# A change to a kernel

A Trainium2 kernel in raw Bass. Each change is traced through the code before it is run; then its result is given, and at the end why.

## The inputs

The reference program's inputs, by name, type and shape:

~~~text
x: float32 [16, 512, 256]
adj: int32 [16, 512, 512]
L0_gnn_Wq: float32 [256, 256]
L0_gnn_Wk: float32 [256, 256]
L0_gnn_Wv: float32 [256, 256]
L0_gnn_Wg: float32 [256, 512]
L0_gnn_bg: float32 [256]
L0_ffn_router_w: float32 [256, 8]
L0_ffn_Wg: float32 [8, 256, 512]
L0_ffn_Wu: float32 [8, 256, 512]
L0_ffn_Wd: float32 [8, 512, 256]
L0_ffn_Sg: float32 [256, 512]
L0_ffn_Su: float32 [256, 512]
L0_ffn_Sd: float32 [512, 256]
~~~

## The kernel

This version passes the check below. Parts that the changes do not touch are left out, as marked.

~~~python
from collections import namedtuple
from contextlib import ExitStack
import concourse.bass as bass
from concourse import mybir
P = 128
F32 = mybir.dt.float32
F32R = mybir.dt.float32r
BF16 = mybir.dt.bfloat16
I32 = mybir.dt.int32
U32 = mybir.dt.uint32
U16 = mybir.dt.uint16
ALU = mybir.AluOpType
ACT = mybir.ActivationFunctionType
AX_X = mybir.AxisListType.X
LN_EPS = 1e-5
MASKED = -1e30
BLOCK = 512
XW = 256 + 4
UNIT_AT = {"L0": 0, "M0": 1, "Q1": 2, "K1": 4, "V0": 6, "V1": 8, "C0": 10, "C1": 11, "R0": 12, "Z0": 14, "Z1": 15, "Z2": 16,
           "Z3": 17, "P0": 18, "P1": 19, "Q0": 22, "K0": 24, "X0": 29, "X1": 30}
HALVES = "QKV"
ACT_AT = {"exp": 5}
DVE_AT = {"choose": 3, "mark": 4, "weigh": 6, "place": 14, "stat": 12, "var": 12, "bias0": 4, "bias1": 16, "gate": (17, 19),
          "x1": (18, 20), "stat2": (19, 21), "var2": 23}
POOL_AT = {"diff": 8, "x1": 10, "rstd": 12, "xn": 13, "rstd2": 24, "xn2": 25}
SCATTER_AT = {16 + j: j for j in range(8)}
SEAM_BANKS = {"L0": 5, "M0": 5, "C0": 4, "C1": 5, "R0": 4, "Z0": 5, "Z1": 4, "Z2": 5, "Z3": 4, "X0": 5, "X1": 4}
LAST_BANKS = {"L0": 5, "M0": 4, "R0": 5}
SEAM_HEAD = 4
SEAM_BEHIND = {"M0": "L0", "C1": "M0", "R0": "C0", "Z0": "C1", "Z1": "R0", "Z2": "Z0", "Z3": "Z1", "X0": "Z2", "X1": "Z3"}
LAST_BEHIND = {"L0": "X0", "M0": "X1", "R0": "L0"}
SEAM_RANKS = 14
SHARED_AT = {21: 0, 24: 1, 27: 2}
FIRST_HIGH, FIRST_LOW = 24, 26
COUNT, SPLIT, TABLES, HALF_TABLES = 7, 8, 9, 10
# ... lines 36 to 54 left out
def attention_phase(nc, sems, held, banks, x, adj, wqkv, wgate, bg, router_w, xn_dram, x1_dram, xt2_dram, xg_dram,
                    ident, msum, xn2, xs, idx, s_scat, region):
    NB, N, D = x.shape
    NT = N // P
    NH = 8
    DK = D // NH
    KF = D // P
    HPT = P // DK
    SCALE = float(DK) ** -0.5
    E = router_w.shape[1]
    TURN = 3
    EXP = 1
    EVAC = 4
    PV = 12
    BACK = 21
    RING = 8
    GRP = 4
    TB_ = 2 * GRP
    HALF = 2 * P
    POS = NH * NT
    if True:
        def sb(name, shape, dt=F32):
            return held.enter_context(nc.sbuf_tensor(name, shape, dt))
        def sem(name):
            return sems.enter_context(nc.semaphore(name))
        S = banks[0:2]
        T = banks[2:4]
        C = banks[4]
        G = banks[5:8]
        QH, QL, KH, KL = range(4)
        SR = 3 * DK
# ... lines 86 to 105 left out
        c_tok = sb("c_tok", [P, NT, D])
        ct_h = sb("ct_h", [P, KF, N], F32R)
        ct_l = sb("ct_l", [P, KF, N], F32R)
        z = sb("z", [P, NT, D])
        diff = sb("diff", [P, NT, D])
        x1 = sb("x1", [P, NT, D])
        xs_meta = f32(xs[:, :, D:XW])
        wg_h = sb("wg_h", [P, 2 * KF, D], F32R)
        wg_l = sb("wg_l", [P, 2 * KF, D], F32R)
        bgt = sb("bgt", [P, D])
        bgh = sb("bgh", [P, D], F32R)
        bg2 = sb("bg2", [P, D], F32R)
        pick2 = sb("pick2", [P, P], F32R)
# ... lines 119 to 182 left out
        s_el = sem("s_el")
        s_rt0 = sem("s_rt0")
        s_lo = sem("s_lo")
        s_half = sem("s_half")
        s_pick = sem("s_pick")
        s_halves = sem("s_halves")
        s_held_pe, s_held_dve, s_held_pool, s_held_sp = (sem(f"s_held_{e}") for e in ("pe", "dve", "pool", "sp"))
        RT_MAX = NT
        RT_IX = RT_MAX + NT
        RT_EF = RT_IX + 1
        RT_OH = RT_EF + 1
        RT_MB = RT_OH + 1
        RT_DL = RT_MB + 1
        RT_MSD = RT_DL + 1
        RT_EA = RT_MSD + 1
        RT_W0 = RT_EA + 1
        RT_W1 = RT_W0 + 3
        RT_MS = RT_W1 + 1
        RT_PICK = RT_MS + 1
        RT_SLOT = RT_PICK + 1
        RT_IDX = RT_SLOT + 1
        RT = RT_IDX
# ... lines 205 to 208 left out
        UNITS = {p: name for name, p in sorted(UNIT_AT.items(), key=lambda x: x[1])}
        ORDER = list(UNITS.values())
        NU = len(ORDER)
        HI = [u for u in ORDER if u[0] in "PQKC"]
        PIECES = {p: [] for p in range(POS)}
        END_AT = {}
# ... lines 215 to 219 left out
        DONE = {p: [u for u in ORDER if END_AT[u] == p] for p in range(POS)}
        def has(b, name, att, pre, post):
            kind = name[0]
            return (late(b) if kind in "RLM" else att if kind == "V" or name in ("Q1", "K1") else
                    post if kind in "CZX" else pre)
        def late(b):
            return b >= 2 if isinstance(b, int) else True
        def unit(b, name):
            return (b + 1) * NU + ORDER.index(name)
        def bank(b, name):
            if b >= NB:
                return banks[(SEAM_BANKS if b == NB else LAST_BANKS)[name]]
            return G[unit(b, name) % 3]
        def hi_index(b, name):
            return (b + 1) * len(HI) + HI.index(name)
        def flags(b):
            return (b + 1) % 2, 0 <= b < NB, b < NB - 1, 1 <= b <= NB
        def behind(b, p, lag, att):
            if p >= lag:
                return b, p - lag, att
            before = att if not isinstance(b, int) else 0 < b <= NB
            return b - 1, p - lag + POS, before
        def tile_of(p):
            return p // 16, p // 8 % 2, p % GRP, 2 * (p // 8 % 2) + p % 8 // GRP
        def pieces(b, p):
            if b == NB and p == UNIT_AT["R0"]:
                return [u for u in PIECES[p] if u[0] != "R0"]
            if b == NB and p == SEAM_RANKS:
                return [("R0", 0, True)] + PIECES[p]
            return PIECES[p]
        def first(b):
            return isinstance(b, int) and b == -1
        def send_head(eng, r, part=range(3)):
            m, j = r // HPT, r % HPT
            for rows in part:
                a, c = [(QH, KH), (QL, KH), (QH, KL)][rows]
                eng.dma_start(f32(stack[DK * rows:DK * rows + DK, r, :, :]),
                              f32(qk[DK * j:DK * j + DK, m, a:c + 1:c - a, :])).then_inc(s_ref[r], 16)
        def sync(sp):
# ... lines 259 to 266 left out
            def refs(batch, unit_done, heads):
                for r in heads:
                    sp.wait_ge(g_free, unit_done)
                    send_head(sp, r)
            def begin(b):
                par, att, pre, post = flags(b)
                B = b + 1
                A = b - 1
# ... lines 275 to 301 left out
            def end(b):
                par, att, pre, post = flags(b)
                B = b + 1
                A = b - 1
# ... lines 306 to 340 left out
        def tensor(pe):
            pe.wait_ge(s_const, 9)
            def split(out, lh, ll, rh, rl, first, last):
                pe.matmul(out, lh, rh, start=first, stop=False)
                pe.matmul(out, lh, rl, start=False, stop=False)
                return pe.matmul(out, ll, rh, start=False, stop=last)
            def turn(out, src, kf):
                for i in range(NT):
                    last = pe.transpose(out[:, P * i:P * i + P], src[:, i, P * kf:P * kf + P], ident[:, :])
                return last
            def do_unit(b, par, name, piece, end):
                B, A = b + 1, b - 1
# ... lines 353 to 423 left out
            def at(b, p):
                par, att, pre, post = flags(b)
                if att:
# ... lines 427 to 433 left out
                    pe.matmul(S[p % 2][:, :], stack[0:SR, hd, 0, P * tq:P * tq + P], stack[0:SR, hd, 1, :],
                              start=True, stop=True).then_inc(s_full, 1)
                eb, ep, was = behind(b, p, TURN, att)
                if was:
# ... lines 438 to 473 left out
        def scalar(act):
            zf = z[:, :, :].rearrange("p i d -> p (i d)")
            df = diff[:, :, :].rearrange("p i d -> p (i d)")
            def evacuate(b, par, name):
                B, A = b + 1, b - 1
# ... lines 479 to 483 left out
                if name[0] == "P":
                    act.activation(xt_h[par][:, k, :], o[:, :], ACT.Copy).then_inc(g_hi, 1)
                elif name[0] in "QK":
                    if name[0] == "Q":
# ... lines 488 to 502 left out
            def second_choice(A):
                act.wait_ge(s_rt, A * RT + RT_DL)
                act.activation(el[:, :], dl[:, :], ACT.Exp).then_inc(s_el, 1)
            def at(b, p):
                par, att, pre, post = flags(b)
                A = b - 1
                if first(b) and p == UNIT_AT["P0"] + 1:
                    act.wait_ge(s_w, 80)
                    act.activation(wqkv_h[:, 0, :], zf[:, 0:3 * D], ACT.Copy).then_inc(s_set, 1)
                    act.activation(wqkv_h[:, 1, :], df[:, 0:3 * D], ACT.Copy).then_inc(s_set, 1)
                if first(b) and p == UNIT_AT["P1"] + 2:
                    act.activation(wg_h[:, :, :], x1[:, :, :], ACT.Copy).then_inc(s_set, 1)
                for name in ["L0"] if b > NB and p == 0 else [] if b > NB and p == 1 else DONE.get(p - 1, []):
                    if name[0] in "RVX":
# ... lines 517 to 527 left out
                if was:
# ... lines 529 to 533 left out
                    act.activation(pt[r][:, j, :, P * (tq % 2):P * (tq % 2) + P],
                                   T[ep % 2][:, :].rearrange("p (k q) -> p k q", q=P),
                                   ACT.Copy).then_inc(t_free, 1)
                eb, ep, was = behind(b, p, EXP, att)
                if was:
# ... lines 539 to 547 left out
                if was and ep % 16 == 0:
                    g = ep // 16
                    act.wait_ge(pv, eb * 4 + 2 * g + 2)
                    if not (isinstance(eb, int) and eb == 0):
                        act.wait_ge(b_full, eb * 2 + g - 1)
                    act.activation(ct[g][:, :], C[:, :], ACT.Copy).then_inc(s_ct, 1)
                if p == ACT_AT["exp"] and late(b):
                    second_choice(b - 2)
# ... lines 556 to 560 left out
        def vector(dve):
# ... lines 562 to 567 left out
            def split_qkv():
                dve.wait_ge(s_set, 3)
                dve.tensor_tensor(wqkv_l[:, 0, :], zf[:, 0:3 * D], f32(wqkv_h[:, 0, :]), ALU.subtract).then_inc(s_lo, 1)
                dve.tensor_tensor(wqkv_l[:, 1, :], df[:, 0:3 * D], f32(wqkv_h[:, 1, :]), ALU.subtract).then_inc(s_lo, 1)
            def prepare():
                dve.memset(msum[:, :], 0.0).then_inc(s_rt0, 1)
                dve.wait_ge(s_const, 9)
                dve.tensor_scalar(xs_meta[:, :, 3], tok_i[:, :], -float(N), None, ALU.add).then_inc(s_rt0, 1)
                dve.tensor_copy(iota_e[:, :], iota_i[:, :]).then_inc(s_rt0, 1)
                dve.wait_ge(s_rt0, 3)
                dve.tensor_scalar(start_e[:, :], iota_e[:, :], float(region), None, ALU.mult).then_inc(s_rt0, 1)
                dve.tensor_copy(bgh[:, :], bgt[:, :]).then_inc(s_set, 1)
                dve.wait_ge(s_pick, 2)
                dve.tensor_copy(rw_wide[:, :, 0:E], rw[:, :, :]).then_inc(s_pick, 1)
                dve.wait_ge(s_set, 5)
                dve.tensor_tensor(wg_l[:, :, :], x1[:, :, :], f32(wg_h[:, :, :]), ALU.subtract).then_inc(s_lo, 1)
                dve.tensor_tensor(bg2[:, :], bgt[:, :], f32(bgh[:, :]), ALU.subtract).then_inc(s_lo, 1)
                dve.wait_ge(s_lo, 4)
                dve.tensor_copy(bg2[0:1, :], bgh[0:1, :]).then_inc(s_lo, 1)
                dve.wait_ge(s_lo, 5)
                dve.wait_ge(s_rt0, 4)
                dve.wait_ge(s_pick, 3)
                dve.nop().then_inc(s_set, 2)
            def scores_mask(b, par, k):
                B = b + 1
                dve.wait_ge(s_adj, B * 32 + 16 * k + 16)
                if not isinstance(b, int) or b >= 1:
                    dve.wait_ge(s_done, b * POS)
                dve.tensor_scalar(bias_q[par][:, 2 * k:2 * k + 2, :], adj_i[:, :, :], 0.0, MASKED,
                                  ALU.is_equal, ALU.mult).then_inc(s_bias, 1)
            def first_batch():
                dve.wait_ge(s_x, 16)
                statistics(xn, stats, s_stat, 0, range(NT))
                variance(stats, mv, vr, s_stat, 0)
                dve.wait_ge(s_rstd, 1)
                for i in range(NT):
                    dve.tensor_scalar(xn[:, i, :], xn[:, i, :], mv[:, i, 0:1], rstd[:, i:i + 1],
                                      ALU.subtract, ALU.mult).then_inc(s_xn, 1)
                scores_mask(-1, 0, 0)
            def low(b, par, name):
                B, A = b + 1, b - 1
# ... lines 609 to 636 left out
            def skip(b, name):
                if name in HI:
                    dve.wait_ge(g_hi, hi_index(b, name) + 1)
                else:
                    dve.wait_ge(g_full, unit(b, name) + 1)
                dve.wait_ge(g_free, unit(b, name))
                dve.nop().then_inc(g_free, 1)
            def statistics(src, st, s, base, tiles):
                if 0 in tiles:
                    dve.wait_ge(s, base)
                for i in tiles:
                    dve.bn_stats(st[:, i, :], src[:, i, :]).then_inc(s, 1)
            def variance(st, m, va, s, base):
                dve.wait_ge(s, base + NT)
                dve.nop().then_inc(s_held_dve, 1)
                for i in range(NT):
                    dve.bn_aggr(m[:, i, :], st[:, i, :]).then_inc(s, 1)
                dve.wait_ge(s, base + 2 * NT)
                dve.tensor_scalar(va[:, :], m[:, :, 1], LN_EPS, None, ALU.add).then_inc(s, 1)
# ... lines 656 to 697 left out
            def weigh(A):
                rt = A * RT
                wv = xs_meta[:, :, 0:2]
                dve.wait_ge(s_el, A + 1)
                dve.wait_ge(s_scat, A * 16 * 2 * NT)
                dve.tensor_scalar(ea[:, :], el[:, :], 1.0, None, ALU.add).then_inc(s_rt, 1)
                dve.wait_ge(s_rt, rt + RT_EA)
                dve.reciprocal(wv[:, :, 0], ea[:, :]).then_inc(s_rt, 1)
                dve.wait_ge(s_rt, rt + RT_W0)
                dve.tensor_copy(xs_meta[:, :, 2], ef[:, :, 0]).then_inc(s_rt, 1)
                dve.tensor_scalar(xs_meta[:, :, 3], xs_meta[:, :, 3], float(N), None, ALU.add).then_inc(s_rt, 1)
                dve.tensor_tensor(wv[:, :, 1], el[:, :], wv[:, :, 0], ALU.mult).then_inc(s_rt, 1)
            def place(b, par):
# ... lines 711 to 724 left out
            def at(b, p):
                par, att, pre, post = flags(b)
                B, A = b + 1, b - 1
# ... lines 728 to 798 left out
        def pool(pool):
            for m in (ident, ident_b):
                pool.memset(m[:, :], 0.0).then_inc(s_const, 1)
            pool.memset(below[:, :], 1.0).then_inc(s_const, 1)
            pool.memset(ones_b[:, :], 1.0).then_inc(s_const, 1)
            pool.memset(mhalf[:, :], -0.5).then_inc(s_half, 1)
            pool.wait_ge(s_const, 4)
            for m in (ident, ident_b):
                pool.affine_select(out=m[:, :], in_=m[:, :], compare_op=ALU.not_equal, fill=1.0, base=0,
                                   pattern=[[-1, P]], channel_multiplier=1).then_inc(s_const, 1)
            pool.affine_select(out=below[:, :], in_=below[:, :], compare_op=ALU.is_gt, fill=0.0, base=0,
                               pattern=[[1, P]], channel_multiplier=-1).then_inc(s_const, 1)
            pool.iota(iota_i[:, :], [[1, E]], base=0, channel_multiplier=0).then_inc(s_const, 1)
# ... lines 812 to 814 left out
            xn2_half = xn2[:, :, :].bitcast(U16).rearrange("p i (d h) -> p i d h", h=2)
            def scatter(A, j):
                if j == 0:
                    pool.wait_ge(s_rt, A * RT + RT_IDX)
                    pool.nop().then_inc(s_held_pool, 1)
                    pool.wait_ge(s_halves, A * 2 + 2)
                i, k = j // 2, j % 2
                pool.indirect_dma_start(
                    out=xg_dram, out_offset=bass.IndirectOffsetOnAxis(ap=idx[:, i, k:k + 1], axis=0),
                    in_=xs[:, i, :], in_offset=None).then_inc(s_scat, 16)
            def at(b, p):
                par, att, pre, post = flags(b)
                B, A = b + 1, b - 1
# ... lines 828 to 857 left out
                if post and p == POOL_AT["xn2"]:
                    pool.wait_ge(s_rstd2, A + 1)
                    if A > 0:
                        pool.wait_ge(g_full, unit(b - 1, "X1") + 1)
                        pool.nop().then_inc(s_held_pool, 1)
                        pool.wait_ge(s_halves, A * 2)
                    for i in range(NT):
                        pool.tensor_scalar(xn2[:, i, :], x1[:, i, :], mv2[:, i, 0:1], rstd2[:, i:i + 1],
                                           ALU.subtract, ALU.mult).then_inc(s_xn2, 1)
                    pool.wait_ge(s_scat, A * 16 * 2 * NT)
                    pool.nop().then_inc(s_held_pool, 1)
                    pool.wait_ge(s_xn2, A * NT + NT)
                    for h in range(2):
                        pool.tensor_copy(xs_half[:, :, D * h:D * h + D], xn2_half[:, :, :, 1 - h]).then_inc(s_halves, 1)
            return at, scatter
        return Attention(sync, tensor, scalar, vector, pool, unit, RT, s_done, t_free, t_full, pv, s_rt, g_full, g_free,
                         s_st, s_ref, s_xnst)
def ffn_phase(nc, sems, held, banks, att, w_dram, xt2_dram, x1_dram, xg_dram, out, ident, msum, s_scat, nb, slots,
              region, experts, inter):
    D = out.shape[1]
    TOKENS = nb * BLOCK
    KF = D // P
    MT = inter // P
    NT = BLOCK // P
    SH = nb
    HB = BLOCK // 2
    NHALF = experts - 1
    NF = ((2 * TOKENS + experts * (HB - 1)) // HB - NHALF) // 2
    NPAIR = NHALF // 2
    NL = NF + NPAIR
    NR = NF + NHALF
    NBLK = SH + NR
    assert NHALF % 2 == 1 and 2 * NF + NHALF == (2 * TOKENS + experts * (HB - 1)) // HB
    GU = 2 * KF * inter
    WC = GU + MT * D
    CH = WC // 3
    assert CH == KF * inter == MT * D
    assert SH % 2 == 0 and NR % 2 == 1 and NT % 2 == 0
    MAXB = TOKENS // BLOCK
    def is_half(r):
        return r in (5, 11, 16, 22, 27, 33) or r == NR - 1
    def tiles(n):
        return NT // 2 if n >= SH and is_half(n - SH) else NT
    def place_of(r):
        halves = sum(is_half(q) for q in range(r))
        return halves if is_half(r) else r - halves
    def acc(r):
        return 16 * sum(tiles(SH + q) for q in range(r))
    assert sum(is_half(r) for r in range(NR)) == NHALF
    W0, W1, WE, WT = range(4)
    UNUSED = experts * region
    if True:
        def sb(name, shape, dt=F32):
            return held.enter_context(nc.sbuf_tensor(name, shape, dt))
        def sem(name):
            return sems.enter_context(nc.semaphore(name))
        GB, UB, TB, OB = banks[0:2], banks[2:4], banks[4:6], banks[6:8]
        raw1 = sb("raw1", [P, WC])
        wh1, wl1 = (sb(name, [P, WC], F32R) for name in ("wh1", "wl1"))
        xh0, xl0 = (sb(name, [P, KF, BLOCK], F32R) for name in ("xh0", "xl0"))
        xb0 = sb("xb0", [P, NT, XW])
        xb1 = sb("xb1", [P, NT, XW])
        xh1, xl1 = (sb(name, [P, KF, BLOCK], F32R) for name in ("xh1", "xl1"))
        ah0, al0 = (sb(name, [P, MT, BLOCK], F32R) for name in ("ah0", "al0"))
        sg = [sb(f"sg{s}", [P, BLOCK]) for s in range(2)]
        am = [sb(f"am{s}", [P, BLOCK]) for s in range(2)]
        ah1, al1 = (sb(name, [P, MT, BLOCK], F32R) for name in ("ah1", "al1"))
        x1b = [sb(f"x1b{s}", [P, NT, D]) for s in range(2)]
# ... lines 926 to 928 left out
        pad = sb("pad", [P, NT, XW])
        padi = sb("padi", [P, NT], I32)
# ... lines 931 to 975 left out
        own = sb("own", [P, 1])
        wa = sb("wa", [P, NT])
        wb = sb("wb", [P, NT])
        RING = 4
        wt = [sb(f"wt{i}", [P, NT]) for i in range(RING)]
        ix = [sb(f"ix{i}", [P, NT], U32) for i in range(RING)]
        xt16 = [sb(f"xt16_{s}", [P, 2 * KF, BLOCK], U16) for s in range(2)]
        xm = [sb(f"xm{s}", [P, NT, XW - D]) for s in range(2)]
        raw0 = sb("raw0", [P, WC])
        wh0, wl0 = (sb(name, [P, WC], F32R) for name in ("wh0", "wl0"))
        raw, wh, wl = [raw0, raw1], [wh0, wh1], [wl0, wl1]
        s_ones = sem("s_ones")
        s_k = sem("s_k")
        s_cnt = sem("s_cnt")
        s_tb = sem("s_tb")
        s_th = sem("s_th")
        s_pad = sem("s_pad")
        s_tail = sem("s_tail")
        s_raws = [sem(f"s_raws{t}") for t in range(3)]
        s_raw = [sem(f"s_raw{s}") for s in range(2)]
        s_xb = [sem(f"s_xb{s}") for s in range(2)]
        s_xt = [sem(f"s_xt{s}") for s in range(2)]
        s_xm = [sem(f"s_xm{s}") for s in range(2)]
        s_word = sem("s_word")
        s_x1b = [sem(f"s_x1b{s}") for s in range(2)]
        s_yb = [sem(f"s_yb{s}") for s in range(2)]
        s_acc = sem("s_acc")
        s_wh = sem("s_wh")
        s_wl = sem("s_wl")
        s_tk = sem("s_tk")
        x_hi = sem("x_hi")
        x_lo = sem("x_lo")
# ... lines 1008 to 1016 left out
        TB_N = 20
        TH_N = 15
        K0 = 9
        K1 = K0 + 8
        TK = 5
        SW = 1
        def flags(n):
            return n % 2, n < SH, None if n == 0 else n <= SH, None if n == NBLK - 1 else n < SH - 1
        def flat(s):
            return xb[s][:, :, :].rearrange("p i w -> p (i w)")[:, 0:KF * BLOCK]
        def parts(n, shared):
            return 0 if shared else (n - SH) * 3 + 3
        def wslot(s, shared):
            return SW if shared else s
        def pool(pool, scatter):
            pool.wait_ge(att.pv, nb * 4)
            pool.memset(fones[:, :], 1.0).then_inc(s_ones, 1)
            pool.iota(ki[:, :], [[BLOCK, MAXB]], base=0, channel_multiplier=0).then_inc(s_k, 1)
            pool.iota(ei[:, :], [[1, experts]], base=0, channel_multiplier=0).then_inc(s_k, 1)
            pool.iota(ji[:, :], [[1, NL]], base=0, channel_multiplier=0).then_inc(s_k, 1)
            pool.iota(padi[:, :], [[P, NT]], base=TOKENS, channel_multiplier=1).then_inc(s_k, 1)
            pool.iota(si[:, :], [[-1, NHALF]], base=NHALF, channel_multiplier=0).then_inc(s_k, 1)
            pool.iota(oi[:, :, :], [[0, NPAIR], [HB, 2]], base=0, channel_multiplier=0).then_inc(s_k, 1)
# ... lines 1040 to 1059 left out
        def sync(sp):
            def run_of(t, n):
                return (t[n * BLOCK:n * BLOCK + BLOCK] if isinstance(n, int) else
                        t[bass.ds(n * BLOCK, BLOCK)]).rearrange("(i p) d -> p i d", i=NT)
            def load_shared(n, s):
                sp.dma_start(flat(s), xt2_dram[n] if isinstance(n, int) else
                             xt2_dram[bass.ds(n, 1)].rearrange("o p c -> p (o c)")).then_inc(s_xb[s], 16)
            def load_x1(n, s):
                sp.dma_start(x1b[s][:, :, :], run_of(x1_dram, n)).then_inc(s_x1b[s], 16)
            def load_weights(n, s):
                r = n - SH
                c = place_of(r)
                e = sp.value_load((htab_e if is_half(r) else tab_e)[0:1, c:c + 1], min_val=0, max_val=experts - 1)
                sp.dma_start(raw[s][:, :], w_dram[bass.ds(e, 1)].rearrange("o p c -> p (o c)")).then_inc(s_raw[s], 16)
            def load_routed(n, s):
                r, tl = n - SH, tiles(n)
                c = place_of(r)
                row = sp.value_load((htab_r if is_half(r) else tab_r)[0:1, c:c + 1], min_val=0,
                                    max_val=UNUSED + (HB if is_half(r) else 0))
                tokens = xg_dram[bass.ds(row, P * tl)]
                sp.dma_start_transpose(xt16[s][:, :, 0:P * tl], tokens.bitcast(U16)[:, 0:2 * D]).then_inc(s_xt[s], 16)
                sp.dma_start(xm[s][:, 0:tl, :], f32(tokens)[:, D:XW].rearrange("(i p) c -> p i c", p=P)
                             ).then_inc(s_xm[s], 16)
            def weights():
                for h in range(len(att.s_ref)):
                    sp.wait_ge(att.s_ref[h], nb * 48)
                for part in range(3):
                    c = slice(CH * part, CH * part + CH)
                    sp.dma_start(raw[SW][:, c], w_dram[experts, :, c]).then_inc(s_raws[part], 16)
            def first():
                sp.wait_ge(att.s_st, (nb - 2) * 32)
                sp.wait_ge(att.s_done, (nb - 1) * slots)
                load_shared(0, 0)
            def second():
                sp.wait_ge(att.s_done, nb * slots)
                load_shared(1, 1)
                sp.wait_ge(att.pv, nb * 4)
                load_x1(0, 0)
                load_x1(1, 1)
            def load_expert(n):
                s = n % 2
                if n == SH - 1:
                    sp.wait_ge(s_tb, TB_N)
                    sp.wait_ge(s_th, TH_N)
                sp.wait_ge(s_wl, 3 if n <= SH else parts(n - 1, False) + 3)
                load_weights(n + 1, 1 - s)
                if n > SH:
                    sp.wait_ge(s_word, (n - SH) * 2)
                    sp.wait_ge(s_tk, (n - SH) * TK)
                sp.nop().then_inc(s_held_sp, 1)
                if n == SH - 1:
                    sp.wait_ge(s_scat, nb * 2 * NT * 16)
                    sp.wait_ge(s_tail, experts * 16)
                    sp.wait_ge(s_pad, 32)
                load_routed(n + 1, 1 - s)
            def body(n):
# ... lines 1116 to 1120 left out
                if after:
                    sp.wait_ge(x_lo, n * KF)
                    sp.nop().then_inc(s_held_sp, 1)
                    load_shared(n + 1, 1 - s)
                if SH - 2 <= n <= NBLK - 3:
                    load_expert(n + 1)
                if n == HALF_TABLES:
                    sp.wait_ge(s_tb, TB_N)
                    sp.dma_start(out[TOKENS:TOKENS + BLOCK].rearrange("(q p) d -> p q d", p=P),
                                 pad[:, :, 0:D]).then_inc(s_pad, 16)
                    sp.dma_start(f32(xg_dram[UNUSED:UNUSED + BLOCK]).rearrange("(q p) d -> p q d", p=P),
                                 pad[:, :, :]).then_inc(s_pad, 16)
                if HALF_TABLES <= n < HALF_TABLES + experts // 2:
                    for e in range(2 * (n - HALF_TABLES), 2 * (n - HALF_TABLES) + 2):
                        row = sp.value_load(ends[0:1, e:e + 1], min_val=0, max_val=(experts - 1) * region + TOKENS)
                        sp.dma_start(f32(xg_dram[bass.ds(row, BLOCK)]).rearrange("(p q) d -> p q d", q=NT),
                                     pad[:, :, :]).then_inc(s_tail, 16)
                if before:
                    for j in range(2):
# ... lines 1140 to 1143 left out
            def end():
                for t in range(2):
                    sp.wait_ge(s_yb[t], SH // 2 * 16)
            return weights, first, second, body, end
        def tensor(pe):
            def split(out_, lh, ll, rh, rl, first, last):
                pe.matmul(out_, lh, rh, start=first, stop=False)
                pe.matmul(out_, lh, rl, start=False, stop=False)
                return pe.matmul(out_, ll, rh, start=False, stop=last)
            def gate_up(n, s, m, shared):
                ws = wslot(s, shared)
                cols = P * tiles(n)
                if m == 0:
                    pe.wait_ge(x_lo, n * 2 + 2)
                if n == 0 and m == 0:
                    pe.wait_ge(att.s_done, nb * slots)
                    pe.wait_ge(att.t_free, nb * slots)
                k0 = n * MT + m
                for w, (bank, free, full) in enumerate([(GB, s_sg, g_full), (UB, s_am, u_full)]):
                    if m == 0:
                        pe.wait_ge(s_wl, parts(n, shared) + 1 + w)
                    if not (isinstance(k0, int) and k0 < 2):
                        pe.wait_ge(free, k0 - 1)
# ... lines 1167 to 1170 left out
                    last.then_inc(full, 1)
            def down(n, s, shared):
                ws = wslot(s, shared)
                pe.wait_ge(s_wl, parts(n, shared) + 3)
                pe.wait_ge(s_al, n * MT + MT)
                for j in range(2):
                    if n == 0:
                        pe.wait_ge(att.g_free, att.unit(nb, "L0"))
                    else:
                        pe.wait_ge(s_y[j], n)
                    for ii in range(tiles(n) // 2):
                        i = tiles(n) // 2 * j + ii
                        for m in range(MT):
                            c = 2 * CH + D * m
                            last = split(OB[j][:, D * ii:D * ii + D], ah[s][:, m, P * i:P * i + P],
                                         al[s][:, m, P * i:P * i + P], wh[ws][:, c:c + D], wl[ws][:, c:c + D],
                                         m == 0, m == MT - 1)
                    last.then_inc(y_full, 1)
            def count_tokens():
                pe.wait_ge(s_ones, 1)
                pe.wait_ge(att.s_rt, nb * att.RT)
                pe.wait_ge(att.g_free, att.unit(nb + 1, "R0") + 1)
                pe.matmul(TB[0][:, 0:experts], fones[:, :], msum[:, :], start=True, stop=True).then_inc(s_cnt, 1)
            def quarter(n, q):
                s, shared, before, after = flags(n)
                if n == COUNT and q == 0:
                    count_tokens()
                gate_up(n, s, q, shared)
                if q == 1:
                    if before is not None:
                        down(n - 1, 1 - s, before)
                if n == NBLK - 1 and q == MT - 1:
                    down(n, s, False)
            return quarter
        def scalar(act):
            def words(n, s):
                tl = P * tiles(n)
                act.wait_ge(s_xt[s], (n - SH - s) * 8 + 16)
                act.wait_ge(x_lo, (n - 1) * KF)
                halves = flat(s).bitcast(U16).rearrange("p (k t h) -> p k t h", k=KF, h=2)
                for h in range(2):
                    act.activation(halves[:, :, 0:tl, 1 - h], xt16[s][:, KF * h:KF * h + KF, 0:tl],
                                   ACT.Copy).then_inc(s_word, 1)
            def high(n, s, shared):
                if shared:
                    act.wait_ge(s_xb[s], (n - s) * 8 + 16)
                else:
                    act.wait_ge(s_word, (n - SH) * 2 + 2)
                if n >= 2:
                    act.wait_ge(u_full, (n - 1) * MT)
                cols = P * tiles(n)
                for k in range(KF):
                    act.activation(xh[s][:, k, 0:cols], flat(s)[:, BLOCK * k:BLOCK * k + cols],
                                   ACT.Copy).then_inc(x_hi, 1)
            def out_(n, s, first):
                act.wait_ge(s_tk, (n - SH) * TK + TK)
                if first:
                    act.wait_ge(s_yb[s], SH // 2 * 16)
                else:
                    act.wait_ge(s_acc, acc(n - 1 - SH))
                for j in range(2):
                    act.wait_ge(y_full, n * 2 + j + 1)
                    for ii in range(tiles(n) // 2):
                        i = tiles(n) // 2 * j + ii
                        last = act.activation(yb[s][:, i, :], OB[j][:, D * ii:D * ii + D], ACT.Copy,
                                              scale=wt[n % RING][:, i:i + 1])
                    last.then_inc(s_y[j], 1)
            def silu(n, s, m):
                k0 = n * MT + m
                cols = P * tiles(n)
                act.wait_ge(g_full, k0 + 1)
                if not (isinstance(k0, int) and k0 < 2):
                    act.wait_ge(s_am, k0 - 1)
                act.activation(sg[m % 2][:, 0:cols], GB[m % 2][:, 0:cols], ACT.Silu).then_inc(s_sg, 1)
                act.wait_ge(s_am, k0 + 1)
                act.activation(ah[s][:, m, 0:cols], am[m % 2][:, 0:cols], ACT.Copy).then_inc(s_ah, 1)
            def prepare(p):
                if p == FIRST_HIGH:
                    high(0, 0, True)
            def quarter(n, q):
                s, shared, before, after = flags(n)
                silu(n, s, q)
                if q == 1:
                    if after is False:
                        words(n + 1, 1 - s)
                    if after is not None:
                        high(n + 1, 1 - s, after)
                    if before is False:
                        out_(n - 1, 1 - s, n <= SH + 2)
                if n == NBLK - 1 and q == MT - 1:
                    out_(n, s, False)
            return prepare, quarter
        def vector(dve):
            step = [0]
            def chain(ins):
                step[0] += 1
                ins.then_inc(s_tb, 1)
                dve.wait_ge(s_tb, step[0])
            def over(a, shape, pattern):
                return a.rearrange(pattern, o=1).to_broadcast(shape)
            def high(s, part):
                c = slice(CH * part, CH * part + CH)
                dve.tensor_copy(wh[s][:, c], raw[s][:, c]).then_inc(s_wh, 1)
            def low(s, part, before):
                dve.wait_ge(s_wh, before + part + 1)
                c = slice(CH * part, CH * part + CH)
                dve.tensor_tensor(wl[s][:, c], raw[s][:, c], f32(wh[s][:, c]), ALU.subtract).then_inc(s_wl, 1)
            def high_routed(n, s, part):
                dve.wait_ge(s_raw[s], (n - SH - s) * 8 + 16)
                if not (isinstance(n, int) and n == SH):
                    if part < 2:
                        dve.wait_ge(u_full, (n - 1) * MT)
                    else:
                        dve.wait_ge(y_full, (n - 1) * 2)
                high(s, part)
            def low_routed(n, s, part):
                low(s, part, parts(n, False))
            def low_x(n, s):
                for k in range(KF):
                    dve.wait_ge(x_hi, n * 2 + k + 1)
                    cols = P * tiles(n)
                    dve.tensor_tensor(xl[s][:, k, 0:cols], flat(s)[:, BLOCK * k:BLOCK * k + cols], f32(xh[s][:, k, 0:cols]), ALU.subtract).then_inc(x_lo, 1)
            def mul(n, s, m):
                k0 = n * MT + m
                dve.wait_ge(u_full, k0 + 1)
                dve.wait_ge(s_sg, k0 + 1)
                if not (isinstance(k0, int) and k0 < 2):
                    dve.wait_ge(s_al, k0 - 1)
                cols = P * tiles(n)
                dve.tensor_tensor(am[m % 2][:, 0:cols], sg[m % 2][:, 0:cols], UB[m % 2][:, 0:cols],
                                  ALU.mult).then_inc(s_am, 1)
                dve.wait_ge(s_ah, k0 + 1)
                dve.tensor_tensor(al[s][:, m, 0:cols], am[m % 2][:, 0:cols], f32(ah[s][:, m, 0:cols]),
                                  ALU.subtract).then_inc(s_al, 1)
            def out_shared(n, s):
                dve.wait_ge(s_x1b[s], (n - s) * 8 + 16)
                if not isinstance(n, int) or n >= 2:
                    dve.wait_ge(s_yb[s], (n - s) * 8)
                for j in range(2):
                    dve.wait_ge(y_full, n * 2 + j + 1)
                    dve.tensor_tensor(yb[s][:, 2 * j:2 * j + 2, :], OB[j][:, :].rearrange("p (i d) -> p i d", d=D),
                                      x1b[s][:, 2 * j:2 * j + 2, :], ALU.add).then_inc(s_y[j], 1)
            def take(n, s):
# ... lines 1314 to 1322 left out
                dve.tensor_copy(own[:, :], (hef if is_half(r) else tef)[:, c:c + 1]).then_inc(s_tk, 1)
                dve.tensor_copy(ix[n % RING][:, 0:tl], xm[s][:, 0:tl, WT]).then_inc(s_tk, 1)
                dve.wait_ge(s_tk, t0 + 2)
                dve.scalar_tensor_tensor(out=wa[:, 0:tl], in0=xm[s][:, 0:tl, WE], scalar=own[:, 0:1],
                                         in1=xm[s][:, 0:tl, W0], op0=ALU.is_equal, op1=ALU.mult).then_inc(s_tk, 1)
                dve.scalar_tensor_tensor(out=wb[:, 0:tl], in0=xm[s][:, 0:tl, WE], scalar=own[:, 0:1],
                                         in1=xm[s][:, 0:tl, W1], op0=ALU.not_equal, op1=ALU.mult).then_inc(s_tk, 1)
                dve.wait_ge(s_tk, t0 + 4)
                dve.tensor_tensor(wt[n % RING][:, 0:tl], wa[:, 0:tl], wb[:, 0:tl], ALU.add).then_inc(s_tk, 1)
            def count_blocks():
                dve.memset(pad[:, :, :], 0.0).then_inc(s_k, 1)
                dve.memset(px[:, :], 0.0).then_inc(s_k, 1)
                dve.memset(pr[:, :], float(UNUSED)).then_inc(s_k, 1)
                dve.wait_ge(s_k, K0)
                dve.tensor_copy(kf_[:, :], ki[:, :]).then_inc(s_k, 1)
                dve.tensor_scalar(kh_[:, :], ki[:, :], float(HB), None, ALU.add).then_inc(s_k, 1)
                dve.tensor_copy(sf[:, :], si[:, :]).then_inc(s_k, 1)
                dve.tensor_copy(of[:, :, :], oi[:, :, :]).then_inc(s_k, 1)
                dve.tensor_copy(ef[:, :], ei[:, :]).then_inc(s_k, 1)
                dve.tensor_copy(jf[:, :], ji[:, :]).then_inc(s_k, 1)
                dve.tensor_copy(pad[:, :, D + WT], padi[:, :]).then_inc(s_k, 1)
                dve.memset(ones_e[:, :], 1.0).then_inc(s_k, 1)
                dve.wait_ge(s_k, K1)
                dve.tensor_scalar(est[:, :], ef[:, :], float(region), None, ALU.mult).then_inc(s_k, 1)
                dve.tensor_scalar(jr[:, :], jf[:, :], float(BLOCK), None, ALU.mult).then_inc(s_k, 1)
                dve.wait_ge(s_k, K1 + 2)
                dve.wait_ge(s_cnt, 1)
                chain(dve.tensor_copy(cnt[:, :], TB[0][:, 0:experts]))
                def count_over(limits, result):
                    chain(dve.tensor_tensor(cmp[:, :, :], over(cnt[:, :], [P, experts, MAXB], "p (e o) -> p e o"),
                                            over(limits[:, :], [P, experts, MAXB], "p (o k) -> p o k"), ALU.is_gt))
                    chain(dve.tensor_reduce(result[:, :], cmp[:, :, :], AX_X, ALU.add))
                count_over(kf_, nblk)
                count_over(kh_, full)
            def split_blocks():
                chain(dve.tensor_tensor(odd[:, :], nblk[:, :], full[:, :], ALU.subtract))
                chain(dve.tensor_tensor_scan(rank[:, :], ones_e[:, :], odd[:, :], 0.0, ALU.mult, ALU.add))
                chain(dve.scalar_tensor_tensor(out=lone[:, :], in0=rank[:, :], scalar=float(NHALF), in1=odd[:, :],
                                               op0=ALU.is_le, op1=ALU.mult))
                chain(dve.tensor_tensor(full[:, :], nblk[:, :], lone[:, :], ALU.subtract))
                chain(dve.tensor_tensor_scan(cum[:, :], ones_e[:, :], full[:, :], 0.0, ALU.mult, ALU.add))
                chain(dve.tensor_tensor(base[:, :], cum[:, :], full[:, :], ALU.subtract))
                chain(dve.scalar_tensor_tensor(out=shift[:, :], in0=base[:, :], scalar=float(BLOCK), in1=est[:, :],
                                               op0=ALU.mult, op1=ALU.subtract))
            def locate_blocks():
                jb = over(jf[:, :], [P, NL, experts], "p (j o) -> p j o")
                dve.tensor_tensor(ge0[:, :, :], jb, over(base[:, :], [P, NL, experts], "p (o e) -> p o e"),
                                  ALU.is_ge).then_inc(s_k, 1)
                chain(dve.tensor_tensor(ge1[:, :, :], jb, over(cum[:, :], [P, NL, experts], "p (o e) -> p o e"),
                                        ALU.is_ge))
                dve.wait_ge(s_k, K1 + 3)
                chain(dve.tensor_tensor(ge0[:, :, :], ge0[:, :, :], ge1[:, :, :], ALU.subtract))
                chain(dve.tensor_tensor(rows[:, :, :], over(jr[:, :], [P, NL, experts], "p (j o) -> p j o"),
                                        over(shift[:, :], [P, NL, experts], "p (o e) -> p o e"), ALU.subtract))
# ... lines 1377 to 1423 left out
            def prepare(p):
                if p in SHARED_AT:
                    part = SHARED_AT[p]
                    if part == 0:
                        dve.wait_ge(att.g_full, att.unit(nb - 1, "V1") + 1)
                        dve.wait_ge(att.s_xnst, nb * 16)
                    dve.wait_ge(s_raws[part], 16)
                    high(SW, part)
                    low(SW, part, 0)
                if p == FIRST_LOW:
                    low_x(0, 0)
            def quarter(n, q):
                s, shared, before, after = flags(n)
                if n == 0 and q == 0:
                    dve.wait_ge(att.t_full, nb * slots)
                if q == 0 and after is False:
                    for part in range(2):
                        high_routed(n + 1, 1 - s, part)
                        low_routed(n + 1, 1 - s, part)
                mul(n, s, q)
                if q == 1:
                    if n == COUNT:
                        count_blocks()
                    if n == SPLIT:
                        split_blocks()
                        locate_blocks()
                    if n == TABLES:
                        tables()
                    if n == HALF_TABLES:
                        half_tables()
                    if after is not None:
                        low_x(n + 1, 1 - s)
                    if after is False:
                        take(n + 1, 1 - s)
                        high_routed(n + 1, 1 - s, 2)
                        low_routed(n + 1, 1 - s, 2)
                    if before:
                        out_shared(n - 1, 1 - s)
            return prepare, quarter
        return Experts(sync, tensor, scalar, vector, pool, NBLK)
def f32(t):
    return t.bitcast(F32)
def program(nc, x, adj, wqkv, wgate, bg, router_w, w_all, out):
    nb, n, d = x.shape
    experts = router_w.shape[1]
    inter = w_all.shape[2] * P // (3 * d)
    tokens = nb * n
    region = tokens + BLOCK
    assert XW == d + 4 and n == BLOCK
    xn_dram = nc.dram_tensor("xn_dram", (tokens, d), F32, kind="Internal").ap()
    x1_dram = nc.dram_tensor("x1_dram", (tokens, d), F32, kind="Internal").ap()
    xt2_dram = nc.dram_tensor("xt2_dram", (nb, P, n * d // P), F32, kind="Internal").ap()
    xg_dram = nc.dram_tensor("xg_dram", (experts * region + BLOCK, XW), I32, kind="Internal").ap()
    with ExitStack() as ctx:
        def sb(name, shape, dt=F32):
            return ctx.enter_context(nc.sbuf_tensor(name, shape, dt))
# ... lines 1480 to 1482 left out
        xs = sb("xs", [P, n // P, XW], I32)
        idx = sb("idx", [P, n // P, 2], U32)
        banks = [ctx.enter_context(nc.psum_tensor(f"bank{i}", [P, 512], F32)) for i in range(8)]
        s_scat = ctx.enter_context(nc.semaphore("s_scat"))
# ... lines 1487 to 1515 left out
            def _(pe):
                seam(nb, slots, ffn.count, att.tensor(pe), ffn.tensor(pe))
            @block.scalar
            def _(act):
                slot = att.scalar(act)
                prepare, step = ffn.scalar(act)
                seam(nb, slots, ffn.count, slot, step, prepare)
            @block.vector
            def _(dve):
                slot = att.vector(dve)
                prepare, step = ffn.vector(dve)
                seam(nb, slots, ffn.count, slot, step, prepare)
            @block.gpsimd
            def _(pool):
                slot, scatter = att.pool(pool)
                for b in range(-1, nb + 2):
                    for p in range(slots):
                        slot(b, p)
                ffn.pool(pool, scatter)
def kernel(x, adj, L0_gnn_Wq, L0_gnn_Wk, L0_gnn_Wv, L0_gnn_Wg, L0_gnn_bg, L0_ffn_router_w,
# ... lines 1536 to 1539 left out
    def rows(w):
        w = np.asarray(w)
        e, k, n = w.shape
        return w.reshape(e, k // P, P, n).transpose(0, 2, 1, 3).reshape(e, P, k // P * n)
# ... lines 1544 to 1555 left out
    for name, a in arrays.items():
        a = np.ascontiguousarray(a)
        in_map[f"in_{name}"] = a
        args.append(nc.dram_tensor(f"in_{name}", a.shape, mybir.dt.from_np(a.dtype), kind="ExternalInput").ap())
    nb, n, d = arrays["x"].shape
    out = nc.dram_tensor("out_x", (nb * n + BLOCK, d), F32, kind="ExternalOutput").ap()
# ... lines 1562 to 1565 left out
~~~

## The check

Each version is built for the chip and then run in the instruction-level simulator with its race detector on. The run must end, and the outputs must be finite and agree with the reference within bounds. A version can fail by a data race, a semaphore race, a deadlock, NaN or inf, wrong values, a read of memory that it has not written, or a refusal by the build. The simulator fills memory that was never written with NaN and refuses most reads of bytes that still belong to an earlier tile.

## Change 1, to the kernel above

~~~diff
--- before.py
+++ after.py
@@ -15,7 +15,7 @@
 LN_EPS = 1e-5
 MASKED = -1e30
 BLOCK = 512
-XW = 256 + 4
+XW = 256 + 8
 UNIT_AT = {"L0": 0, "M0": 1, "Q1": 2, "K1": 4, "V0": 6, "V1": 8, "C0": 10, "C1": 11, "R0": 12, "Z0": 14, "Z1": 15, "Z2": 16,
            "Z3": 17, "P0": 18, "P1": 19, "Q0": 22, "K0": 24, "X0": 29, "X1": 30}
 HALVES = "QKV"
@@ -109,7 +109,7 @@
         z = sb("z", [P, NT, D])
         diff = sb("diff", [P, NT, D])
         x1 = sb("x1", [P, NT, D])
-        xs_meta = f32(xs[:, :, D:XW])
+        xs_meta = f32(xs[:, :, XW - 4:XW])
         wg_h = sb("wg_h", [P, 2 * KF, D], F32R)
         wg_l = sb("wg_l", [P, 2 * KF, D], F32R)
         bgt = sb("bgt", [P, D])
@@ -868,7 +868,7 @@
                     pool.nop().then_inc(s_held_pool, 1)
                     pool.wait_ge(s_xn2, A * NT + NT)
                     for h in range(2):
-                        pool.tensor_copy(xs_half[:, :, D * h:D * h + D], xn2_half[:, :, :, 1 - h]).then_inc(s_halves, 1)
+                        pool.tensor_copy(xs_half[:, :, XW * h:XW * h + D], xn2_half[:, :, :, h]).then_inc(s_halves, 1)
             return at, scatter
         return Attention(sync, tensor, scalar, vector, pool, unit, RT, s_done, t_free, t_full, pv, s_rt, g_full, g_free,
                          s_st, s_ref, s_xnst)
@@ -915,8 +915,8 @@
         raw1 = sb("raw1", [P, WC])
         wh1, wl1 = (sb(name, [P, WC], F32R) for name in ("wh1", "wl1"))
         xh0, xl0 = (sb(name, [P, KF, BLOCK], F32R) for name in ("xh0", "xl0"))
-        xb0 = sb("xb0", [P, NT, XW])
-        xb1 = sb("xb1", [P, NT, XW])
+        xb0 = sb("xb0", [P, NT, D])
+        xb1 = sb("xb1", [P, NT, D])
         xh1, xl1 = (sb(name, [P, KF, BLOCK], F32R) for name in ("xh1", "xl1"))
         ah0, al0 = (sb(name, [P, MT, BLOCK], F32R) for name in ("ah0", "al0"))
         sg = [sb(f"sg{s}", [P, BLOCK]) for s in range(2)]
@@ -979,8 +979,7 @@
         RING = 4
         wt = [sb(f"wt{i}", [P, NT]) for i in range(RING)]
         ix = [sb(f"ix{i}", [P, NT], U32) for i in range(RING)]
-        xt16 = [sb(f"xt16_{s}", [P, 2 * KF, BLOCK], U16) for s in range(2)]
-        xm = [sb(f"xm{s}", [P, NT, XW - D]) for s in range(2)]
+        xm = [sb(f"xm{s}", [P, NT, 4]) for s in range(2)]
         raw0 = sb("raw0", [P, WC])
         wh0, wl0 = (sb(name, [P, WC], F32R) for name in ("wh0", "wl0"))
         raw, wh, wl = [raw0, raw1], [wh0, wh1], [wl0, wl1]
@@ -994,9 +993,7 @@
         s_raws = [sem(f"s_raws{t}") for t in range(3)]
         s_raw = [sem(f"s_raw{s}") for s in range(2)]
         s_xb = [sem(f"s_xb{s}") for s in range(2)]
-        s_xt = [sem(f"s_xt{s}") for s in range(2)]
         s_xm = [sem(f"s_xm{s}") for s in range(2)]
-        s_word = sem("s_word")
         s_x1b = [sem(f"s_x1b{s}") for s in range(2)]
         s_yb = [sem(f"s_yb{s}") for s in range(2)]
         s_acc = sem("s_acc")
@@ -1077,8 +1074,10 @@
                 row = sp.value_load((htab_r if is_half(r) else tab_r)[0:1, c:c + 1], min_val=0,
                                     max_val=UNUSED + (HB if is_half(r) else 0))
                 tokens = xg_dram[bass.ds(row, P * tl)]
-                sp.dma_start_transpose(xt16[s][:, :, 0:P * tl], tokens.bitcast(U16)[:, 0:2 * D]).then_inc(s_xt[s], 16)
-                sp.dma_start(xm[s][:, 0:tl, :], f32(tokens)[:, D:XW].rearrange("(i p) c -> p i c", p=P)
+                halves = tokens.bitcast(U16).rearrange("t (h c) -> (t h) c", h=2)
+                words = flat(s).bitcast(U16).rearrange("p (k w) -> p k w", k=KF)
+                sp.dma_start_transpose(words[:, :, 0:2 * P * tl], halves[:, 0:D]).then_inc(s_xb[s], 16)
+                sp.dma_start(xm[s][:, 0:tl, :], f32(tokens)[:, XW - 4:XW].rearrange("(i p) c -> p i c", p=P)
                              ).then_inc(s_xm[s], 16)
             def weights():
                 for h in range(len(att.s_ref)):
@@ -1103,8 +1102,8 @@
                     sp.wait_ge(s_th, TH_N)
                 sp.wait_ge(s_wl, 3 if n <= SH else parts(n - 1, False) + 3)
                 load_weights(n + 1, 1 - s)
+                sp.wait_ge(x_lo, n * KF)
                 if n > SH:
-                    sp.wait_ge(s_word, (n - SH) * 2)
                     sp.wait_ge(s_tk, (n - SH) * TK)
                 sp.nop().then_inc(s_held_sp, 1)
                 if n == SH - 1:
@@ -1203,19 +1202,8 @@
                     down(n, s, False)
             return quarter
         def scalar(act):
-            def words(n, s):
-                tl = P * tiles(n)
-                act.wait_ge(s_xt[s], (n - SH - s) * 8 + 16)
-                act.wait_ge(x_lo, (n - 1) * KF)
-                halves = flat(s).bitcast(U16).rearrange("p (k t h) -> p k t h", k=KF, h=2)
-                for h in range(2):
-                    act.activation(halves[:, :, 0:tl, 1 - h], xt16[s][:, KF * h:KF * h + KF, 0:tl],
-                                   ACT.Copy).then_inc(s_word, 1)
-            def high(n, s, shared):
-                if shared:
-                    act.wait_ge(s_xb[s], (n - s) * 8 + 16)
-                else:
-                    act.wait_ge(s_word, (n - SH) * 2 + 2)
+            def high(n, s):
+                act.wait_ge(s_xb[s], (n - s) * 8 + 16)
                 if n >= 2:
                     act.wait_ge(u_full, (n - 1) * MT)
                 cols = P * tiles(n)
@@ -1246,15 +1234,13 @@
                 act.activation(ah[s][:, m, 0:cols], am[m % 2][:, 0:cols], ACT.Copy).then_inc(s_ah, 1)
             def prepare(p):
                 if p == FIRST_HIGH:
-                    high(0, 0, True)
+                    high(0, 0)
             def quarter(n, q):
                 s, shared, before, after = flags(n)
                 silu(n, s, q)
                 if q == 1:
-                    if after is False:
-                        words(n + 1, 1 - s)
                     if after is not None:
-                        high(n + 1, 1 - s, after)
+                        high(n + 1, 1 - s)
                     if before is False:
                         out_(n - 1, 1 - s, n <= SH + 2)
                 if n == NBLK - 1 and q == MT - 1:
@@ -1340,7 +1326,7 @@
                 dve.tensor_copy(of[:, :, :], oi[:, :, :]).then_inc(s_k, 1)
                 dve.tensor_copy(ef[:, :], ei[:, :]).then_inc(s_k, 1)
                 dve.tensor_copy(jf[:, :], ji[:, :]).then_inc(s_k, 1)
-                dve.tensor_copy(pad[:, :, D + WT], padi[:, :]).then_inc(s_k, 1)
+                dve.tensor_copy(pad[:, :, XW - 4 + WT], padi[:, :]).then_inc(s_k, 1)
                 dve.memset(ones_e[:, :], 1.0).then_inc(s_k, 1)
                 dve.wait_ge(s_k, K1)
                 dve.tensor_scalar(est[:, :], ef[:, :], float(region), None, ALU.mult).then_inc(s_k, 1)
@@ -1469,7 +1455,7 @@
     inter = w_all.shape[2] * P // (3 * d)
     tokens = nb * n
     region = tokens + BLOCK
-    assert XW == d + 4 and n == BLOCK
+    assert XW == d + 8 and n == BLOCK
     xn_dram = nc.dram_tensor("xn_dram", (tokens, d), F32, kind="Internal").ap()
     x1_dram = nc.dram_tensor("x1_dram", (tokens, d), F32, kind="Internal").ap()
     xt2_dram = nc.dram_tensor("xt2_dram", (nb, P, n * d // P), F32, kind="Internal").ap()
~~~

### Trace

1. The hunks in order.
- `XW` goes from 260 to 264: widens `xs`, `pad`, `xg_dram`.
- `xs_meta` moves to words 260..263 of each `xs` row.
- Pool half copies: destination `xs_half[:, :, XW*h : XW*h+D]`, source half `h` instead of `1-h`; `s_halves`.
- `xb0`, `xb1` shrink to `[P, NT, D]`.
- `xt16` removed; `xm` stays 4 wide.
- `s_xt`, `s_word` removed.
- `load_routed`: the transpose writes `flat(s)` and increments `s_xb[s]`; metadata read from `XW-4:XW`.
- `load_expert`: adds `sp.wait_ge(x_lo, n * KF)`, drops the `s_word` wait.
- ScalarE `words` removed; `high` always waits on `s_xb[s]`.
- The two call sites of `high`.
- The pad token index moves to word `XW-4+WT` = 263.
- The assert becomes `d + 8`.

2. Sizes: D = 256, KF = 2, NT = 4, BLOCK = 512. The definition of `xs_half` is left out; the old slices `D*h:D*h+D` mark it as the 16-bit view of `xs`. A row of `xs` is now 264 words, which is 528 half-words.

3. Who writes each half-word of an `xs` row?
- h = 0: `xs_half[:, :, 0:256]`, half-words 0..255, words 0..127.
- h = 1: `xs_half[:, :, 264:520]`, half-words 264..519, words 132..259.
- `xs_meta` = words 260..263, half-words 520..527. `weigh` writes `wv[:, :, 0]`, `wv[:, :, 1]`, `xs_meta[:, :, 2]`; `prepare` and `weigh` write `xs_meta[:, :, 3]`.

Half-words 256..263, words 128..131, belong to none of these. In the old layout data filled words 0..255 and metadata 256..259, so the row was fully covered. The new layout leaves a 16-byte hole in each of the four rows of every partition.

4. Is the hole closed elsewhere? `xs` is allocated in `program` as `sb("xs", [P, n // P, XW], I32)`. No printed line memsets it, and the diff adds no write. The printed memsets cover `msum`, `ident`, `below`, `ones_b`, `mhalf`, `fones`, `pad`, `px`, `pr` and `ones_e`. Parts of `pool`, `program` and `place` are left out. On the printed lines words 128..131 of `xs` are never written.

5. Is the hole read? `scatter(A, j)` issues `indirect_dma_start(out=xg_dram, ..., in_=xs[:, i, :])`, the whole 264-word row. First trip: A = 0, j = 0, i = 0, after `s_rt >= RT_IDX` and `s_halves >= 2`. The source covers words 0..263 of tile 0, so 128..131 are included. Every later scatter does the same for i = 0..3, twice each. This reads bytes that the kernel has not written, on every schedule, in the attention phase.

6. Does the hole reach arithmetic? `halves[:, 0:D]` takes half-words 0..255 and 264..519 of each token row. The `xm` load takes words 260..263. Neither touches words 128..131 of `xg_dram`. NaN fill would be copied to DRAM by a plain move on an I32 tensor and stop there. The fault is the read itself at step 5, and no NaN reaches an output this way.

7. Does the transpose rebuild the floats? `halves` has shape `[2*P*tl, 264]`, cut to 256 columns; row `2t + h` holds half h of token t. `words` is `[128, 2, 1024]` half-words, cut to `2*P*tl`: 1024 for a full block, 512 for a half block. In the old code `xt16[s][:, KF*h + k, t]` received column `128*(KF*h + k) + p`, so the same convention sends column `128k + p` of row `2t + h` to `words[p, k, 2t + h]`. That is half-word h of float `flat[p, 512k + t]`. Pool wrote `xn2_half[..., h]` into half h, so the low half lands low and the high half high. The values agree with what `high` reads at `flat(s)[:, BLOCK*k : BLOCK*k+cols]`.

8. Is the transpose legal? The Trainium skill, page "DMA: Bandwidth & Descriptors", asks for an HWDGE queue, an SBUF destination, a 2-byte dtype, a partition count that is a multiple of 16 and 32-byte SBUF alignment. The queue is SP, the destination `xb[s]` has 128 partitions, the view is U16, and chunk k starts 2048 bytes in. The DRAM row pitch is 528 bytes. The Trainium skill does not say what pitch the source needs or how many rows one transpose may carry (1024 now, 512 before). A refusal stays possible but is not shown. `flat(s)` still fits: NT·D = 1024 = KF·BLOCK.

9. `s_xb[s]` counts. `high(n, s)` waits for `(n - s) * 8 + 16`. Block 0: 16. Block 1: 16. SH is even, so slot 0 has SH/2 shared loads, SH·8 in all; block SH adds 16 and the wait is SH·8 + 16, a match. Block SH+1: `(SH+1-1)*8 + 16`, again one load past the shared ones. Block SH+2: SH·8 + 32. The last block, NBLK−1 = SH+NR−1, is even and follows the same rule. One DMA per block increments the semaphore.

10. Can two loads be in flight on one `s_xb[s]`, or overwrite `xb` early? `load_expert(n)` loads block n+1 into slot 1−s, last used by block n−1. The new wait `x_lo >= n*KF` = 2n means `low_x` of blocks 0..n−1 has completed, two increments each. `low_x(n-1)` waits for `x_hi >= 2(n-1)+k+1`, so ScalarE's `high(n-1)` reads are complete, and so is its wait on the earlier load. For n = SH−1 the target is 2SH−2, covering shared block SH−2. Both readers and the earlier DMA are behind this line.

11. Can the new wait deadlock? `body(n)` calls `load_expert(n+1)`, which needs `low_x(n)`; VectorE runs that in quarter (n−1, 1), after `high(n)`, which needs the load of block n, issued in `body(n-2)` or by `load_shared`. The weights for block n+2 go out before the wait. `low_x(n)` sits behind `high_routed(n)`, whose weights were issued two bodies earlier. The first call, `body(SH-2)`, needs `low_x(SH-2)`, fed by a shared load issued in `body(SH-3)`. No cycle shows; the head of `body` is left out.

12. Waits removed with `words`. The `s_xt` wait is replaced by the `s_xb` wait; the `x_lo >= (n-1)*KF` guard moves to SP at the same value (block m = n+1 gives (m−1)·KF). The `s_word` wait on SP guarded `xt16`, which is gone. `xm` keeps its `s_tk` guard. All transposes still come from SP, a single stream.

13. Pad rows. `pad` is memset in full at its new width, so pad rows have no hole; word 263 takes `padi` and arrives as `xm[..., WT]`. `pad[:, :, 0:D]` for `out` is zeros. Space falls by 8 KiB a partition from `xt16`.

14. Weighing. Semaphore counts, the reuse of `xb` and the half-word layout all close. One fault remains and holds on every schedule: the first scatter reads words 128..131 of `xs`, which no printed line writes. A build refusal of the new transpose would come earlier but rests on nothing printed. If the unwritten bytes were only carried along, the outputs would be right. The forecast is a failure at the first scatter, as a read of memory never written.

Verdict before the run: it reads memory that it has not written, or goes out of bounds (chance of passing: 27 in 100).

### Result

The version read memory that it had not written, or went out of bounds.

~~~text
RuntimeError: Attempt to read data for sbuf tensor xs (id: 9) accessed memory that's partially uninitialized
~~~

## Trying a fix

Steps 3 to 5 found it: the tensor in the message is `xs`, and `XW` = 264 leaves words 128..131 of each row unwritten, while `in_=xs[:, i, :]` reads all 264. The repair must write those four words once and order that write before the first scatter, without changing the new row layout.

~~~diff
--- before.py
+++ after.py
@@ -185,4 +185,5 @@
         s_lo = sem("s_lo")
         s_half = sem("s_half")
+        s_hole = sem("s_hole")
         s_pick = sem("s_pick")
         s_halves = sem("s_halves")
@@ -803,5 +804,7 @@
             pool.memset(ones_b[:, :], 1.0).then_inc(s_const, 1)
             pool.memset(mhalf[:, :], -0.5).then_inc(s_half, 1)
+            pool.memset(f32(xs[:, :, D // 2:XW // 2]), 0.0).then_inc(s_hole, 1)
             pool.wait_ge(s_const, 4)
+            pool.wait_ge(s_hole, 1)
             for m in (ident, ident_b):
                 pool.affine_select(out=m[:, :], in_=m[:, :], compare_op=ALU.not_equal, fill=1.0, base=0,
~~~

The memset covers words 128..131 in all four rows of every partition. Pool waits for it before any scatter, and no printed writer touches those words again. Its own semaphore leaves every existing count alone; change 1 removed three, so the total stays lower. The remaining risk is a fault hidden until now: the transpose of 1024 rows at a 528-byte pitch, its word layout, or a race on the `xb` buffers. Steps 7 and 9 to 11 make a pass more likely. Chance of passing: 77 in 100.

The patched version passed the check.

The run confirms that the memset and its wait remove the unwritten read and that no further fault shows in the simulator; the patched version was not run on a chip. The patch only quiets the check: no result depends on the four words, so it mends nothing that a chip would compute wrongly. It keeps all of change 1 and costs a small write and one semaphore. The wait stands once, early in Pool's stream.

## Why change 1 failed

The rule comes from the check: a DMA's SBUF source that is partly unwritten may as a rule not be read. In the passing kernel the same scatter was safe because the data filled words 0..255 and the metadata words 256..259.

By the code only the checker objects: `halves[:, 0:D]` and the `xm` load from `XW - 4:XW` skip the four words of the hole, so a chip would copy stale bytes into `xg_dram` and leave them there (not run).

The trace in hindsight. The forecast was right. Steps 3 and 5 decided it. Step 4 is false in one detail: its list of printed memsets, "`msum`, `ident`, `below`, ...", omits `ident_b`, which `for m in (ident, ident_b)` also clears; the finding is unaffected. Step 2 inferred `xs_half` from its old slices, and steps 4 and 11 rested on left-out lines. The message and the repair together settle that no left-out line fills the hole before the scatter reads it. The patched version passes with the transpose and the waits of `ffn_phase` as change 1 left them, which settles the build doubt of step 8 and, for the simulator, steps 7, 9, 10 and 11.

To carry over. When a change adds padding to a row that a DMA moves whole, list the writer of every word of the new row, the padding included. The check refuses a source that is partly unwritten even when no later load uses those words.
